# A change to a kernel

A Trainium2 kernel in raw Bass. Each change is traced through the code before it is run; then its result is given, and at the end why.

## The inputs

From the reference program:

~~~python
kernel_name = 'mk_vit_tower_postln_d4_tok_img1024_r4_d58ed1'
~~~

The reference program's inputs, by name, type and shape:

~~~text
x: float32 [32, 3, 96, 96]
L0_tok_W_lin: float32 [256, 768]
L0_tok_b_lin: float32 [256]
L0_tok_class_token: float32 [1, 1, 256]
L0_tok_position_embeddings: float32 [1, 37, 256]
L0_attn_w_attn: float32 [256, 768]
L0_attn_b_attn: float32 [768]
L0_attn_w_proj: float32 [256, 256]
L0_attn_b_proj: float32 [256]
L0_ffn_w1: float32 [1024, 256]
L0_ffn_b1: float32 [1024]
L0_ffn_w2: float32 [256, 1024]
L0_ffn_b2: float32 [256]
L1_attn_Wq: float32 [256, 512]
L1_attn_Wk: float32 [256, 512]
L1_attn_Wv: float32 [256, 512]
L1_attn_Wa: float32 [256, 512]
L1_attn_ba: float32 [512]
L1_attn_Wo: float32 [512, 256]
L1_attn_gamma: float32 [256]
L1_attn_beta: float32 [256]
L1_ffn_w1: float32 [256, 1024]
L1_ffn_b1: float32 [1024]
L1_ffn_w2: float32 [1024, 256]
L1_ffn_b2: float32 [256]
L2_attn_W_qkv: float32 [768, 256]
L2_attn_b_qkv: float32 [768]
L2_attn_W_o: float32 [256, 256]
L2_attn_b_o: float32 [256]
L2_ffn_router_kernel_DE: float32 [256, 8]
L2_ffn_kernel_gating_EDF: float32 [8, 256, 512]
L2_ffn_kernel_up_EDF: float32 [8, 256, 512]
L2_ffn_kernel_down_EFD: float32 [8, 512, 256]
L3_attn_w_down_q: float32 [128, 256]
L3_attn_w_down_kv: float32 [128, 256]
L3_attn_w_up_q: float32 [1024, 128]
L3_attn_w_up_k: float32 [1024, 128]
L3_attn_w_up_v: float32 [1024, 128]
L3_attn_w_out: float32 [256, 1024]
L3_attn_ln_scale: float32 [256]
L3_attn_ln_bias: float32 [256]
L3_ffn_clip_x: float32 [1]
L3_ffn_clip_down: float32 [1]
L3_ffn_w_gate: float32 [704, 256]
L3_ffn_w_up: float32 [704, 256]
L3_ffn_w_down: float32 [256, 704]
~~~

## The kernel

This version passes the check below. Parts that the changes do not touch are left out, as marked.

~~~python
import concourse.bass as bass
from concourse import mybir
from contextlib import ExitStack
F32 = mybir.dt.float32
F32R = mybir.dt.float32r
BF16 = mybir.dt.bfloat16
I32 = mybir.dt.int32
U32 = mybir.dt.uint32
ALU = mybir.AluOpType
ACT = mybir.ActivationFunctionType
AX = mybir.AxisListType
B, T, D = 32, 37, 256
PER = 3
R = PER * T
# ... lines 15 to 30 left out
SUMS = B * T + 128
def after(eng, sem, n):
    if not isinstance(n, int) or n > 0:
        eng.wait_ge(sem, n)
# ... lines 35 to 49 left out
        self.nc, self.dram = nc, dram
        sb = nc.alloc_sbuf_tensor
        self.X = sb("X", [128, NT, D], F32)
# ... lines 53 to 66 left out
        for name, rows, n, small in parts:
# ... lines 68 to 74 left out
class Stage:
    def __init__(self, core, stack, name):
        self.nc, self.stack, self.name, self.all = core.nc, stack, name, []
    def sem(self, name):
# ... lines 79 to 81 left out
    def sems(self, names):
        return [self.sem(n) for n in names.split()]
# ... lines 84 to 91 left out
def load_next(sp, loads, sem):
    for dst, src in loads:
        sp.dma_start(dst, src).then_inc(sem, 16)
# ... lines 95 to 107 left out
def embed(core, weights, tables, mine, next_loads, next_sem):
    nc, X = core.nc, core.X
    nf = 6
    RING = 4
    with ExitStack() as stack:
# ... lines 113 to 117 left out
        patches_in = [st.sem(f"patches_in{n}") for n in range(RING)]
        THIRDS = [slice(0, 2), slice(2, 4), slice(4, 6)]
        w_in = [st.sem(f"w_in{n}") for n in range(len(THIRDS))]
        high, low, w_high, w_low, y_ps, y_done = st.sems("high low w_high w_low y_ps y_done")
        wl, wl_dram = cols(weights["tok_w"], nf, D), cols(core.dram["tok_w"], nf, D)
        with nc.Block() as block:
            @block.sync
            def _(sp):
                for n, c in enumerate(THIRDS):
                    sp.dma_start(wl[:, c], wl_dram[:, c]).then_inc(w_in[n], 16)
                for t in range(NT):
                    after(sp, low, t - RING + 1)
                    sp.dma_start(ring[:, t % RING], core.dram["patches"][t]).then_inc(patches_in[t % RING], 16)
# ... lines 131 to 183 left out
IMGS = 6
UNITS = [(u, list(range(2 * u, min(2 * u + 2, NT))), list(range(IMGS * u, min(IMGS * u + IMGS, B)))) for u in range(-(-B // IMGS))]
NU = len(UNITS)
NP = B // 2
PR = 64 + T
def pairs_of(units):
    return min(3 * units, NP)
def head_of(cq, e):
    return 8 * (cq % 2) + 2 * (cq // 2) + e
def pair_attention(core, name, w, mine, next_loads, next_sem, scale, prep=None, route=None):
    nc, X = core.nc, core.X
# ... lines 195 to 199 left out
    with ExitStack() as stack:
# ... lines 201 to 206 left out
        by_tile = sb("by_tile", [128, 2, 2, 2, 8 * 17])
# ... lines 208 to 212 left out
        OT = sb("OT", [128, 2, B * T])
        xb = sb("xb", [128, 2, 2, D])
        z = sb("z", [128, 2, 2, D])
# ... lines 216 to 224 stand in the diff
        if route:
            rt_ps, rt_done, blank_set, blank_out = st.sems("rt_ps rt_done blank_set blank_out")
# ... lines 227 to 231 left out
        scores = core.psum[:PR, S0:S0 + 4, 0:4 * T].rearrange("p j (h k) -> p j h k", h=4)
        def width(u):
# ... lines 234 to 241 stand in the diff
            @block.sync
            def _(sp):
                load_next(sp, next_loads, next_sem)
                def move_values(u):
                    images, n = UNITS[u][2], len(UNITS[u][1])
                    sp.wait_ge(v_done, u + 1)
                    after(sp, o_ps, pairs_of(u - 1))
# ... lines 249 to 261 stand in the diff
                    sp.wait_ge(blank_set, 1)
                    sp.dma_start(core.dram["expert_sums"][SUMS:SUMS + B * T, :].rearrange("(p n) d -> p n d", p=2 * T),
# ... lines 264 to 273 stand in the diff
                nc.gpsimd.memset(P[:, :, :, T:64], 0.0).then_inc(zeroed, 1)
                nc.gpsimd.memset(V[:], 0.0).then_inc(zeroed, 1)
                if route:
                    nc.gpsimd.memset(blank[:], 0.0).then_inc(blank_set, 1)
                pool.wait_ge(mine[0], mine[1])
                def biased(u):
                    after(pool, z_done, u - 1)
                    for m, t in enumerate(UNITS[u][1]):
                        last = nc.gpsimd.tensor_tensor(xb[:R, u % 2, m], X[:R, t, :], bo, ALU.add)
                    last.then_inc(xb_done, 1)
                def norm(u):
                    p, n = u % 2, len(UNITS[u][1])
# ... lines 286 to 288 left out
                    nc.gpsimd.tensor_tensor(rs[:R, p, 0:n], rs[:R, p, 0:n], core.nhalf[:R, 0:n], ALU.pow)
                    pool.drain()
                    for m, t in enumerate(UNITS[u][1]):
# ... lines 292 to 303 stand in the diff
            @block.scalar
            def _(act):
                act.wait_ge(mine[0], mine[1])
# ... lines 307 to 312 stand in the diff
                                             core.bank(M1)[:, 0:4 * R].rearrange("p (t c r) -> p c t r", t=2, c=KD), ACT.Copy).then_inc(xT_done, 1)
                    else:
                        nc.scalar.activation(xT[:, u % 2, :, 0:2 * T], cols(core.bank(M1)[:, 0:KD * R], KD, R)[:, :, T:R], ACT.Copy).then_inc(xT_done, 1)
                def q_out(u):
                    act.wait_ge(q_ps, u + 1)
                    after(act, s_ps, pairs_of(u - 1))
# ... lines 319 to 321 left out
                    last.then_inc(q_done, 1)
                def k_out(u):
                    act.wait_ge(k_ps, u + 1)
                    act.wait_ge(set_up, 1)
                    after(act, s_ps, pairs_of(u - 1))
# ... lines 327 to 330 left out
                    last.then_inc(k_done, 1)
                def exps(s):
                    act.wait_ge(shifted, s + 1)
                    nc.scalar.activation(P[:PR, s % 2, :, 0:T], P[:PR, s % 2, :, 0:T], ACT.Exp, scale=scale).then_inc(exp_done, 1)
                def p_T(s, half):
                    act.wait_ge(pt_ps, 2 * s + half + 1)
                    after(act, o_ps, s - 1)
                    nc.scalar.activation(PT[:PR, s % 2, 4 * half:4 * half + 4].rearrange("p n (b q) -> p n b q", b=2),
                                         cols(core.bank(PTB)[:PR, 0:512], 4, 128).rearrange("p n (b q) -> p n b q", b=2)[:, :, :, 0:T], ACT.Copy).then_inc(pt_done, 1)
# ... lines 340 to 348 left out
                for s in range(STEPS):
                    u = s // 3
                    if 1 <= s <= NP:
                        p_T(s - 1, 0)
                    if u + 1 < NU and s % 3 == 0:
# ... lines 354 to 360 stand in the diff
                    if s < NP:
                        exps(s)
                    if u + 1 < NU and s % 3 == 0:
                        q_out(u + 1)
                    if route and s == NP:
                        for b in range(ROUTED // 2):
                            act.wait_ge(rt_ps, b + 1)
                            bank = core.bank(M1 if b == 3 else S0 + b)
                            nc.scalar.activation(route.XT[:, :, 2 * b * R:2 * (b + 1) * R].rearrange("p c (t r) -> p c t r", t=2),
# ... lines 370 to 375 left out
            def _(dve):
# ... lines 377 to 382 left out
                nc.vector.memset(by_tile[:], 1.0)
                dve.drain()
                def shift(s):
                    dve.wait_ge(s_ps, s + 1)
# ... lines 387 to 389 left out
                    after(dve, pt_ps, 2 * (s - 1))
                    nc.vector.tensor_tensor(P[:PR, s % 2].rearrange("p (j h) k -> p j h k", j=4)[:, :, :, 0:T], scores,
                                            peaks.unsqueeze(3).broadcast_to([PR, 4, 4, T]), ALU.subtract).then_inc(shifted, 1)
                def normalise(s):
                    o = core.bank(OB)[:PR, 0:272].rearrange("p (c e d) -> p c e d", c=8, e=2)
                    dve.wait_ge(o_ps, s + 1)
# ... lines 396 to 399 left out
                    nc.vector.tensor_tensor(O[:PR, s % 2].rearrange("p c (e d) -> p c e d", e=2),
                                            o[:, :, :, 0:16],
                                            r.unsqueeze(3).broadcast_to([PR, 8, 2, 16]), ALU.mult).then_inc(o_done, 1)
# ... lines 403 to 409 stand in the diff
                                                       bv[:rows].rearrange("p (e c d) -> p e c d", e=2, c=8), ALU.add)
                    last.then_inc(v_done, 1)
                def residual(u):
                    p, n = u % 2, len(UNITS[u][1])
                    dve.wait_ge(y_ps, u + 1)
                    dve.wait_ge(xb_done, u + 1)
                    after(dve, norm_done, u - 1)
# ... lines 417 to 424 left out
                v_out(0)
                dve.wait_ge(zeroed, 1)
                for s in range(STEPS):
                    u = s // 3
                    if s >= 2:
# ... lines 430 to 439 stand in the diff
                    if prep and s == 4:
                        take_maximum(core, prep.peak[:, 1:2], prep.w2).then_inc(pmax_in, 1)
# ... lines 442 to 449 left out
                if prep:
                    dve.wait_ge(norm_done, AHEAD // 2)
                    maximum_of_x(core, core.maxima[:R, 0:1], 0, AHEAD)
                residual(NU - 1)
            @block.tensor
# ... lines 455 to 461 stand in the diff
                                                     core.ident[:R, :R])
                    mm.then_inc(xT_ps, 1)
                def project(u, bank, first, sem):
# ... lines 465 to 469 left out
                    mm.then_inc(sem, 1)
                def q_project(u):
                    pe.wait_ge(xT_done, u + 1)
                    after(pe, z_done, u - 2)
# ... lines 474 to 483 stand in the diff
                                                  wqkv[:, kd, 2 * D:3 * D], start=kd == 0, stop=kd == KD - 1)
                    mm.then_inc(v_ps, 1)
                def score(s):
                    u = s // 3
                    pe.wait_ge(q_done, u + 1)
                    pe.wait_ge(k_done, u + 1)
                    after(pe, shifted, s)
# ... lines 491 to 493 left out
                    for c in range(2):
                        for b in range(2):
                            a = at(2 * s + b)
                            for j in range(4):
                                rows = slice(32 * j, 32 * j + 32)
                                mm = nc.tensor.matmul(core.bank(S0 + j)[64 * b:64 * b + T, 2 * c * T:2 * (c + 1) * T],
                                                      qT[rows, u % 2, c, a:a + T], kT[rows, u % 2, c, :, a:a + T],
                                                      start=False, stop=c == 1)
                    mm.then_inc(s_ps, 1)
                def p_T(s, half):
                    pe.wait_ge(exp_done, s + 1)
                    after(pe, pt_done, 2 * s + half)
                    for i in range(4):
                        cq = 4 * half + i
                        mm = nc.tensor.transpose(core.bank(PTB)[:PR, 128 * i:128 * i + PR],
                                                 P[:PR, s % 2, 2 * cq:2 * cq + 2].rearrange("p e k -> p (e k)")[:, 0:PR], core.ident[:PR, :PR])
# ... lines 510 to 516 stand in the diff
                        pe.wait_ge(pt_done, 2 * s + half + 1)
                        for cq in range(4 * half, 4 * half + 4):
                            for b in range(2):
# ... lines 520 to 523 left out
                    mm.then_inc(o_ps, 1)
                def o_T(s):
                    pe.wait_ge(o_done, s + 1)
# ... lines 527 to 531 left out
                def o_project(u):
                    pe.wait_ge(oT_done, pairs_of(u + 1))
                    pe.wait_ge(q_done, min(u + 3, NU))
                    after(pe, z_done, u)
                    for m, t in enumerate(UNITS[u][1]):
                        first = min(PER * t, B - PER) * T
# ... lines 538 to 541 left out
                def routed_T():
                    pe.wait_ge(shifted, NP)
                    pe.wait_ge(v_done, NU)
                    pe.wait_ge(norm_done, ROUTED // 2)
# ... lines 546 to 552 left out
                def routed_logits(first, last):
                    pe.wait_ge(rt_done, last // 2)
                    pe.wait_ge(next_sem, 16 * len(next_loads))
                    for t in range(first, last):
                        router_logits(core, route.XT, route.router, t)
# ... lines 558 to 560 left out
                v_project(0)
                pe.wait_ge(zeroed, 1)
                pe.wait_ge(set_up, 3)
                for s in range(STEPS):
# ... lines 565 to 567 left out
                    if route and s == NP:
                        routed_T()
                    if 1 <= s <= NP:
                        p_T(s - 1, 0)
                    if u + 1 < NU:
# ... lines 573 to 581 stand in the diff
                        p_T(s - 1, 1)
                    if u + 1 < NU and s % 3 == 0:
# ... lines 584 to 588 left out
                    if route and s == NP:
                        routed_logits(0, ROUTED // 2)
                if route:
                    routed_logits(ROUTED // 2, ROUTED)
                o_project(NU - 1)
        st.clear()
def latent_attention(core, w, mine, next_loads, next_sem, scale, prep, lead):
    nc, X = core.nc, core.X
# ... lines 597 to 600 left out
    with ExitStack() as stack:
# ... lines 602 to 617 left out
        (pvar, x_staged, xT_ps, xT_done, c_ps, c_done, qk_ps, turned, rotated, nat_ps, nat_done, half_ps, s_ps, shifted, exp_done, sum_ready, p_ready,
         pt_ps, pt_done, u_ps, u_done, o_ps, oT_done, y_ps, z_done, var_ready, norm_done, zeroed, gaps_set) = st.sems(
            "pvar x_staged xT_ps xT_done c_ps c_done qk_ps turned rotated nat_ps nat_done half_ps s_ps shifted exp_done sum_ready p_ready "
            "pt_ps pt_done u_ps u_done o_ps oT_done y_ps z_done var_ready norm_done zeroed gaps_set")
# ... lines 622 to 626 left out
        def width(u):
            return len(UNITS[u][2]) * T
        def unit_of(s):
            return s // 3
        def own(img):
            return slice(img % IMGS * T, (img % IMGS + 1) * T)
        TILE_AT = {4: 0, 5: 1, 7: 2, 8: 3, 10: 4, 11: 5, 13: 6, 14: 7, 15: 8, 16: 9}
        def projected(s):
            return sum(at <= s for at in TILE_AT)
        def pairs_for(t):
            return min((PER * t + PER - 1) // 2, NP - 1) + 1
        def turns(s):
            u, k = unit_of(s), s % 3
            return [(u + 1, n) for n in ((0, 1, 2), (3, 4, 5), (6, 7))[k]] if u + 1 < NU else []
        with nc.Block() as block:
# ... lines 642 to 645 left out
            def _(pool):
                def stage(u):
                    n = len(UNITS[u][1])
                    after(pool, xT_ps, u)
# ... lines 650 to 654 left out
                    for m, t in enumerate(UNITS[u][1]):
                        last = nc.gpsimd.tensor_scalar(xin[:R, m], X[:R, t, :], pmv[:R, m, 0:1], prs[:R, m:m + 1], ALU.subtract, ALU.mult)
                    last.then_inc(x_staged, 1)
                def combine(u, n):
                    i, e = NQK * u + n, slice(0, width(u))
                    pool.wait_ge(turned, i + 1)
                    after(pool, s_ps, pairs_of(u - 1))
# ... lines 662 to 668 left out
                def norm(u):
                    p, n = u % 2, len(UNITS[u][1])
# ... lines 671 to 675 left out
                    for m, t in enumerate(UNITS[u][1]):
                        last = nc.gpsimd.tensor_scalar(X[:R, t, :], z[:R, p, m], mv[:R, p, m, 0:1], rs[:R, p, m:m + 1],
                                                       ALU.subtract, ALU.mult)
                    last.then_inc(norm_done, 1)
# ... lines 680 to 699 left out
            def _(act):
                act.wait_ge(mine[0], mine[1])
                def x_T(u):
                    act.wait_ge(xT_ps, u + 1)
# ... lines 704 to 714 left out
                    last.then_inc(xT_done, 1)
# ... lines 716 to 726 left out
                def exps(s):
                    act.wait_ge(shifted, s + 1)
                    nc.scalar.activation(P[:PR, s % 2, :, 0:T], P[:PR, s % 2, :, 0:T], ACT.Exp, scale=scale).then_inc(exp_done, 1)
                def p_T(s, half):
                    act.wait_ge(pt_ps, 2 * s + half + 1)
                    after(act, u_ps, 2 * (s - 1))
                    nc.scalar.activation(PT[:PR, s % 2, 4 * half:4 * half + 4].rearrange("p n (b q) -> p n b q", b=2),
                                         cols(core.bank(PTB)[:PR, 0:512], 4, 128).rearrange("p n (b q) -> p n b q", b=2)[:, :, :, 0:T], ACT.Copy).then_inc(pt_done, 1)
                def o_T(s, half):
                    at = 2 * s % RING * T
                    act.wait_ge(o_ps, 2 * s + half + 1)
# ... lines 738 to 771 left out
            def _(dve):
# ... lines 773 to 790 left out
                def shift(s):
                    dve.wait_ge(s_ps, s + 1)
# ... lines 793 to 796 left out
                    nc.vector.tensor_tensor(P[:PR, s % 2].rearrange("p (j h) k -> p j h k", j=2)[:, :, :, 0:T], scores,
                                            peaks.unsqueeze(3).broadcast_to([PR, 2, 8, T]), ALU.subtract).then_inc(shifted, 1)
                def sums(s):
                    dve.wait_ge(exp_done, s + 1)
# ... lines 801 to 861 left out
                dve.wait_ge(norm_done, AHEAD_L3 // 2)
# ... lines 863 to 865 left out
            def _(pe):
                pe.wait_ge(mine[0], mine[1])
                def x_T(u):
# ... lines 869 to 875 left out
                    mm.then_inc(xT_ps, 1)
                def latents(u):
                    pe.wait_ge(xT_done, u + 1)
# ... lines 879 to 908 left out
                def score(s, rows2):
# ... lines 910 to 914 left out
                    for g in range(4):
                        for b in range(2):
                            for h in range(2):
                                for j in range(2):
                                    rows = slice(64 * rows2 + 32 * j, 64 * rows2 + 32 * j + 32)
# ... lines 920 to 923 left out
                    mm.then_inc(s_ps if rows2 else half_ps, 1)
                def p_T(s, half):
# ... lines 926 to 931 left out
                    mm.then_inc(pt_ps, 1)
                def gather(s, half):
                    pe.wait_ge(pt_done, 2 * s + half + 1)
                    pe.wait_ge(nat_done, s + 1)
                    after(pe, u_done, 2 * s + half)
                    for b in range(2):
                        for e in range(2):
                            rows = slice(64 * e, 64 * e + T)
# ... lines 940 to 942 left out
                def values(s, half):
# ... lines 944 to 950 left out
                    mm.then_inc(o_ps, 1)
# ... lines 952 to 962 left out
                def weights_T(i):
                    s, b, used = prep.ROUNDS[i]
                    pe.wait_ge(p_quantised, 3)
                    if used is None:
                        pe.wait_ge(turned, NQK * NU)
                    elif used < 0:
                        pe.wait_ge(shifted, NP)
                    else:
                        pe.wait_ge(pT_done, used + 1)
                    for dst, src in prep.pieces(i, core.bank(b)):
                        rows = src.shape[0]
# ... lines 974 to 1034 left out
def decay_attention(core, w, mine, next_loads, next_sem):
    nc, X = core.nc, core.X
    nh, hd, DI = 8, 64, 512
    with ExitStack() as stack:
# ... lines 1039 to 1061 left out
        (pvar, x_staged, xT_ps, xT_high, xT_low, q_ps, q_done, k_ps, k_done, n2_ready, rn_ready, v_ps, v_done, a_ps, a_clamped,
         la_high, la_low, e_ps, e_done, qT_ps, qs_done, kT_ps, kT_done, ks_done, s_ps, s_done, oT_ps, oT_done,
         y_ps, z_done, var_ready, rstd_ready, norm_done, set_up, w_high, w_low, mask_turn, rstd_of_first, x_first) = st.sems(
# ... lines 1065 to 1068 left out
        with nc.Block() as block:
# ... lines 1070 to 1105 left out
            def _(act):
# ... lines 1107 to 1109 left out
                def body(i, p):
# ... lines 1111 to 1121 left out
                    if F:
                        act.wait_ge(xT_ps, f + 1)
# ... lines 1124 to 1136 left out
                    if F:
                        act.wait_ge(k_ps, f + 1)
                        after(act, kT_ps, f - 1)
                        after(act, n2_ready, f - 1)
                        nc.scalar.activation(k[:R, pf], core.bank(7)[:R, :], ACT.Copy).then_inc(k_done, 1)
# ... lines 1142 to 1148 left out
                        act.wait_ge(q_ps, f + 1)
                        after(act, qT_ps, f - 1)
                        nc.scalar.activation(q[:R, pf], core.bank(6)[:R, :], ACT.Copy).then_inc(q_done, 1)
                tile_loop(act, body, 4)
            @block.vector
            def _(dve):
# ... lines 1155 to 1174 left out
                def body(i, p):
# ... lines 1176 to 1190 left out
                    if live(i, 4):
                        dve.wait_ge(rstd_ready, n + 1)
                        nc.vector.tensor_scalar(X[:R, n, :], z[:R, pn], mv[:R, pn, 0:1], rs[:R, pn],
                                                ALU.subtract, ALU.mult).then_inc(norm_done, 1)
# ... lines 1195 to 1209 left out
                    if F:
                        dve.wait_ge(k_done, f + 1)
# ... lines 1212 to 1229 left out
                    if F:
                        dve.wait_ge(rn_ready, f + 1)
                        dve.wait_ge(v_ps, f + 1)
                        after(dve, oT_ps, f - 1)
                        nc.vector.tensor_tensor(cols(V[:R, pf], nh, hd), cols(core.bank(7)[:R, :], nh, hd),
                                                n2[:R, pf].unsqueeze(2).broadcast_to([R, nh, hd]), ALU.mult).then_inc(v_done, 1)
                    if G:
                        dve.wait_ge(s_ps, g + 1)
# ... lines 1238 to 1243 left out
            def _(pe):
# ... lines 1245 to 1250 left out
                def body(i, p):
# ... lines 1252 to 1266 left out
                    if F:
# ... lines 1268 to 1272 left out
                        for c in range(KD):
                            mm = nc.tensor.transpose(core.bank(5)[:, c * R:(c + 1) * R].rearrange("p (t i) -> p i t", i=PER),
                                                     xin[:R, pf, c * 128:(c + 1) * 128], core.ident[:R, :R])
                        mm.then_inc(xT_ps, 1)
# ... lines 1277 to 1279 left out
                    if O:
                        pe.wait_ge(v_done, t + 1)
                        pe.wait_ge(s_done, 2 * (t + 1))
                        after(pe, z_done, t)
                        for h in range(nh):
                            po = h % 2 * hd
                            mm = nc.tensor.matmul(core.bank(4)[po:po + hd, h // 2 * R:(h // 2 + 1) * R].rearrange("p (i t) -> p t i", i=PER),
# ... lines 1287 to 1289 left out
                    if G:
                        pe.wait_ge(xT_low, upto(i))
                        pe.wait_ge(k_done, g + 1)
                        transposes(k).then_inc(kT_ps, 1)
                    if F:
                        pe.wait_ge(xT_low, f + 1)
                        after(pe, q_done, f)
                        project(core.bank(6), pf, 0).then_inc(a_ps, 1)
                    if G:
                        pe.wait_ge(kT_done, g + 1)
                        pe.wait_ge(q_done, g + 1)
                        transposes(q).then_inc(qT_ps, 1)
                    if F:
                        after(pe, v_done, f)
                        project(core.bank(7), pf, 1).then_inc(k_ps, 1)
                        pe.wait_ge(a_clamped, f + 1)
                        project(core.bank(6), pf, 2).then_inc(q_ps, 1)
# ... lines 1307 to 1311 left out
                    if F:
                        pe.wait_ge(k_done, f + 1)
                        project(core.bank(7), pf, 3).then_inc(v_ps, 1)
                    if G:
# ... lines 1316 to 1318 left out
                        for b in reversed(range(NBLK)):
                            lo, hi = PER * b * BLOCK, PER * min((b + 1) * BLOCK, T)
# ... lines 1321 to 1325 left out
                        mm.then_inc(s_ps, 1)
# ... lines 1327 to 1333 left out
class GroupNorm:
    def __init__(self, core, st, sb):
        self.core = core
        self.stat, self.mv, self.rs = sb("stat", [128, NT, 6]), sb("mv", [128, NT, 2]), sb("rs", [128, NT, 1])
        self.var_ready, self.rstd_ready, self.norm_done = st.sems("var_ready rstd_ready norm_done")
# ... lines 1339 to 1348 left out
    def norm(self, dve, g):
        t0, k = GROUPS[g]
        dve.wait_ge(self.rstd_ready, g + 1)
        for t in range(t0, t0 + k):
            x = self.core.X[:R, t, :]
            self.core.nc.vector.tensor_scalar(x, x, self.mv[:R, t, 0:1], self.rs[:R, t],
                                              ALU.subtract, ALU.mult).then_inc(self.norm_done, 1)
# ... lines 1356 to 1374 left out
class Route:
    def __init__(self, core, w):
# ... lines 1377 to 1382 stand in the diff
        self.xin = cols(core.areas[0][:, 5888:6400], 2, D)
        self.stat, self.mv, self.rs = sb("stat", [128, 2, 6]), sb("mv", [128, 2, 2]), sb("rs", [128, 2])
class Int8Weights:
    def __init__(self, stack, nc, w):
# ... lines 1387 to 1390 left out
        parts = [slice(0, 1024), slice(1024, 2048)]
        self.quarters = [x[:, p] for x in (self.w1, self.w2) for p in parts]
        self.quantised = [x[:, p] for x in (self.w1q, self.w2q) for p in parts]
class GluWeights:
    I = 704
    CH = [(c * 128, min(128, 704 - c * 128)) for c in range(-(-704 // 128))]
# ... lines 1397 to 1413 left out
    def pieces(self, i, bank):
        out = []
        for n, (kind, b) in enumerate(self.GROUPS_OF[i]):
            for u in range(2):
                c = 2 * b + u
                o, rows = self.CH[c]
                for k in range(KD):
                    at = n * 512 + (u * KD + k) * 128
                    if kind == "d":
                        out.append((bank.bitcast(BF16)[:rows, at:at + 128], self.quantised[2][:, k, o:o + rows]))
# ... lines 1424 to 1426 left out
    def columns(self, i, bank):
        out = []
        for n, (kind, b) in enumerate(self.GROUPS_OF[i]):
            src = bank.bitcast(BF16)[:, n * 512:(n + 1) * 512]
            if kind == "d":
                for u in range(2):
                    rows = self.CH[2 * b + u][1]
                    out.append((self.dT[:rows, 2 * b + u, :], src[:rows, u * D:(u + 1) * D]))
# ... lines 1435 to 1440 left out
    return core.nc.vector.tensor_reduce(out, src, AX.X, ALU.max, apply_absolute_value=True)
def maximum_of_x(core, out, first, last):
    return take_maximum(core, out, core.X[:R, first:last].rearrange("p t d -> p (t d)"))
def group_cols(t0, n):
    return slice(t0 * R, (t0 + n) * R)
def pe_transpose_x(core, pe, XT_ps, src, ident, bf, evacuated, ready=None):
# ... lines 1447 to 1477 left out
def wide_cols(g):
    t0, n = WIDE[g]
    return slice(t0 * R, (t0 + n) * R)
# ... lines 1481 to 1496 left out
    def __init__(self, core, st, sb, groups=GROUPS):
        self.core, self.groups = core, groups
# ... lines 1499 to 1537 left out
    nc, X = core.nc, core.X
# ... lines 1539 to 1705 left out
    nc, X = core.nc, core.X
# ... lines 1707 to 1716 left out
        A = sb("sum", [128, 1, W6])
# ... lines 1718 to 1931 left out
def experts_ffn(core, w, mine, next_loads, next_sem, route, lead):
    nc, X = core.nc, core.X
# ... lines 1934 to 1936 left out
    rows, sums = core.dram["expert_rows"], core.dram["expert_sums"]
    SPLIT = [slice(0, 96), slice(96, R)]
    AGAIN = NT * R - B * T
    WHOLE = NT - 1
    PAIR = [slice(0, 64), slice(64, 128)]
    with ExitStack() as stack:
# ... lines 1943 to 1946 left out
        GATE, UP, DOWN = (slice(n * KD * NF, (n + 1) * KD * NF) for n in range(3))
        area = core.areas[0][:, KD * NEX:]
        XT = route.XT
# ... lines 1950 to 1978 left out
        slot, which = sb("slot", [128, 2, NT]), sb("which", [128, 2, NT])
        ended, owner = cols(W1[:, 0:NH * NEX], NH, NEX), sb("owner", [128, NH])
# ... lines 1981 to 1987 stand in the diff
            "gates_in ups_in downs_in got0 got1 got2 got3 got4 got5 added back0 back1 back2 xt_ps xt_done lg_ps shifted exp_done top_ready top_exp "
            "set_up both_done rank_ps marked tiled placed mark_ps gates_marked gate_ps source_done owner_done target_done lead_var lead_rstd x2_ps x2_done g_ps u_ps silu_done prod_done "
# ... lines 1990 to 1992 left out
        HALVES = [slice(0, 6), slice(6, NT)]
        tail = SplitNorm(core, st, sb, ENDS)
        def by_tile(dram, p, t0, k):
            return dram[t0 * R:(t0 + k) * R, :].rearrange("(t p) d -> p t d", p=R)[p]
# ... lines 1997 to 2008 stand in the diff
                for g, (t0, k) in enumerate(ENDS):
                    whole = min(k, WHOLE - t0)
                    for first in (0, SUMS):
                        table = sums[first:first + B * T, :]
# ... lines 2013 to 2015 left out
                        for p in SPLIT:
                            sp.dma_start(into[p, 0:whole, :], by_tile(table, p, t0, whole)).then_inc(back[g], 16)
                        if whole < k:
                            sp.dma_start(into[:R, whole, :], table[B * T - R:, :]).then_inc(back[g], 16)
            @block.gpsimd
            def _(pool):
# ... lines 2022 to 2027 stand in the diff
                                                 bass.IndirectOffsetOnAxis(ap=source[:, j:j + 1], axis=0)).then_inc(got[j % RING], 16)
# ... lines 2029 to 2034 stand in the diff
                    nc.gpsimd.indirect_dma_start(sums[:, :], bass.IndirectOffsetOnAxis(ap=target[:, j:j + 1], axis=0), Y[:, j % 2, :], None,
                                                 compute_op=ALU.add).then_inc(added, 16)
# ... lines 2037 to 2056 left out
            def _(act):
# ... lines 2058 to 2062 left out
                act.wait_ge(shifted, 1)
                nc.scalar.activation(lg[:R], lg[:R], ACT.Exp)
                nc.scalar.activation(g2[:R], g2[:R], ACT.Exp).then_inc(exp_done, 1)
# ... lines 2066 to 2075 left out
                def second_half(j, part, sem):
                    nc.scalar.activation(W1[:, part], EW[:, owns[j], part], ACT.Copy).then_inc(sem, 1)
# ... lines 2078 to 2101 left out
            def _(dve):
# ... lines 2103 to 2133 left out
                V.memset(both[:AGAIN, WHOLE], 0.0).then_inc(both_done, 1)
                V.tensor_tensor(lg[:R], lg[:R], top[:R, :, 0:1].broadcast_to([R, NT, NEX]), ALU.subtract)
                V.tensor_tensor(g2[:R], top[:R, :, 0:2], top[:R, :, 0:1].broadcast_to([R, NT, 2]), ALU.subtract).then_inc(shifted, 1)
# ... lines 2137 to 2199 left out
                dve.wait_ge(exp_done, 1)
# ... lines 2201 to 2301 left out
            def _(pe):
# ... lines 2303 to 2342 left out
                def half(j, bank, part, sem):
# ... lines 2344 to 2348 left out
                    mm.then_inc(sem, 1)
# ... lines 2350 to 2399 left out
def quantised_glu(core, w, mine, out, prep):
    nc, X = core.nc, core.X
    CH, NC_ = prep.CH, prep.NC
    with ExitStack() as stack:
# ... lines 2404 to 2432 left out
        with nc.Block() as block:
            @block.sync
            def _(sp):
                skip = (NT * PER - B) * T
                for t0, k in ENDS[:ON_ACT]:
                    sp.wait_ge(tail.act_norm, t0 + k)
                    by_row = out[t0 * R:(t0 + k) * R, :].rearrange("(t p) d -> p t d", p=R)
                    for rows in (slice(0, 96), slice(96, R)):
                        sp.dma_start(by_row[rows], X[rows, t0:t0 + k, :]).then_inc(stored, 16)
                sp.wait_ge(tail.dve_norm, 1)
                for rows in (slice(skip, skip + 64), slice(skip + 64, R)):
                    sp.dma_start(out[(NT - 1) * R + rows.start - skip:(NT - 1) * R + rows.stop - skip, :], X[rows, NT - 1, :]).then_inc(stored, 16)
# ... lines 2445 to 2600 left out
def tower(nc, dram, out):
    core = Core(nc, dict(dram, expert_rows=nc.dram_tensor("expert_rows", (B * T, D), F32).ap(),
                         expert_sums=nc.dram_tensor("expert_sums", (2 * SUMS, D), F32).ap()))
    sems = [nc.alloc_semaphore(f"weights_loaded_{n}") for n in range(len(PARTS))]
# ... lines 2605 to 2641 left out
    def row(a, rows=R):
# ... lines 2643 to 2718 left out
def kernel(**inputs):
# ... lines 2720 to 2724 left out
    dram = {n: nc.dram_tensor(n, a.shape, mybir.dt.from_np(a.dtype), kind="ExternalInput").ap() for n, a in arrays.items()}
# ... lines 2726 to 2729 left out
~~~

## The check

Each version is built for the chip and then run in the instruction-level simulator with its race detector on. The run must end, and the outputs must be finite and agree with the reference within bounds. A version can fail by a data race, a semaphore race, a deadlock, NaN or inf, wrong values, a read of memory that it has not written, or a refusal by the build. The simulator fills memory that was never written with NaN and refuses most reads of bytes that still belong to an earlier tile.

## Change 1, to the kernel above

~~~diff
--- before.py
+++ after.py
@@ -216,9 +216,9 @@
         stat, mv, rs = sb("stat", [128, 2, 2, 6]), sb("mv", [128, 2, 2, 2]), sb("rs", [128, 2, 2])
         mask = sb("mask", [128, 4, T], BF16)
         bkm = sb("bkm", [128, 2, 2])
-        (xT_ps, xT_done, q_ps, q_done, k_ps, k_done, v_ps, v_done, v_moved, s_ps, shifted, exp_done, pt_ps, pt_done, o_ps, o_done,
+        (xT_ps, xT_done, q_ps, q_done, k_ps, k_done, v_ps, v_done, even_moved, odd_moved, s_ps, shifted, exp_done, pt_ps, pt_done, o_ps, o_done,
          oT_ps, oT_done, y_ps, z_done, var_ready, norm_done, xb_done, zeroed, set_up) = st.sems(
-            "xT_ps xT_done q_ps q_done k_ps k_done v_ps v_done v_moved s_ps shifted exp_done pt_ps pt_done o_ps o_done "
+            "xT_ps xT_done q_ps q_done k_ps k_done v_ps v_done even_moved odd_moved s_ps shifted exp_done pt_ps pt_done o_ps o_done "
             "oT_ps oT_done y_ps z_done var_ready norm_done xb_done zeroed set_up")
         if prep:
             pmax_in, pmax_out, p_scales, p_scaled = st.sems("pmax_in pmax_out p_scales p_scaled")
@@ -234,8 +234,9 @@
             return len(UNITS[u][2]) * T
         def at(img):
             return (img % IMGS) * T
-        def moves(units):
-            return 16 * sum(2 * min(PER, len(UNITS[u][2])) for u in range(units))
+        v_moved = (even_moved, odd_moved)
+        def moves(u):
+            return 16 * sum(2 * min(PER, len(UNITS[v][2])) for v in range(u % 2, u + 1, 2))
         def rows_of(u):
             return R if len(UNITS[u][1]) == 2 else width(u)
         with nc.Block() as block:
@@ -249,13 +250,7 @@
                     for i in range(min(PER, len(images))):
                         for e in range(2):
                             sp.dma_start(V[64 * e:64 * e + T, u % 2].rearrange("p (m i) e c -> p m i e c", m=2)[:, 0:n, i, e],
-                                         by_tile[i * T:(i + 1) * T, u % 2, 0:n, e]).then_inc(v_moved, 16)
-                def copy_rows(u):
-                    sp.wait_ge(norm_done, u + 1)
-                    for table, sem in (("expert_rows", route.rows_out), ("expert_sums", route.sums_out)):
-                        by_row = core.dram[table][2 * u * R:2 * (u + 1) * R, :].rearrange("(t p) d -> p t d", p=R)
-                        for rows in (slice(0, 96), slice(96, R)):
-                            sp.dma_start(by_row[rows], X[rows, 2 * u:2 * (u + 1), :]).then_inc(sem, 16)
+                                         by_tile[i * T:(i + 1) * T, u % 2, 0:n, e]).then_inc(v_moved[u % 2], 16)
                 sp.wait_ge(zeroed, 2)
                 move_values(0)
                 if route:
@@ -264,10 +259,7 @@
                                  blank[:2 * T].unsqueeze(1).broadcast_to([2 * T, B // 2, D])).then_inc(blank_out, 16)
                 for u in range(1, NU):
                     move_values(u)
-                    if route and u >= 2:
-                        copy_rows(u - 2)
                 if route:
-                    copy_rows(NU - 2)
                     sp.wait_ge(blank_out, 16)
             @block.gpsimd
             def _(pool):
@@ -292,12 +284,20 @@
                         last = nc.gpsimd.tensor_scalar(X[:R, t, :], z[:R, p, m], mv[:R, p, m, 0:1], rs[:R, p, m:m + 1],
                                                        ALU.subtract, ALU.mult)
                     last.then_inc(norm_done, 1)
+                def copy_rows(u):
+                    pool.wait_ge(norm_done, u + 1)
+                    for table, sem in (("expert_rows", route.rows_out), ("expert_sums", route.sums_out)):
+                        by_row = core.dram[table][2 * u * R:2 * (u + 1) * R, :].rearrange("(t p) d -> p t d", p=R)
+                        for rows in (slice(0, 96), slice(96, R)):
+                            pool.dma_start(by_row[rows], X[rows, 2 * u:2 * (u + 1), :]).then_inc(sem, 16)
                 biased(0)
                 biased(1)
                 for u in range(NU):
                     norm(u)
                     if u + 2 < NU:
                         biased(u + 2)
+                    if route and u < NU - 1:
+                        copy_rows(u)
                     if prep and u == 1:
                         pool.wait_ge(pmax_in, 1)
                         nc.gpsimd.partition_all_reduce(prep.top[:], prep.peak[:], 128, bass.bass_isa.ReduceOp.max).then_inc(pmax_out, 1)
@@ -307,6 +307,7 @@
                 def x_T(u):
                     act.wait_ge(xT_ps, u + 1)
                     after(act, v_ps, u - 1)
+                    after(act, k_ps, u - 1)
                     tiles = UNITS[u][1]
                     if len(tiles) == 2:
                         nc.scalar.activation(xT[:, u % 2].rearrange("p c (t r) -> p c t r", t=2),
@@ -354,7 +355,7 @@
                         x_T(u + 1)
                     if s >= 2:
                         o_T(s - 2)
-                    if u + 1 < NU and s % 3 == 1:
+                    if u + 1 < NU and s % 3 == 2:
                         k_out(u + 1)
                     if 1 <= s <= NP:
                         p_T(s - 1, 1)
@@ -403,7 +404,7 @@
                 def v_out(u):
                     n, rows = len(UNITS[u][1]), rows_of(u)
                     dve.wait_ge(v_ps, u + 1)
-                    after(dve, v_moved, moves(u - 1))
+                    after(dve, v_moved[u % 2], moves(u - 2) if u >= 2 else 0)
                     for m in range(n):
                         last = nc.vector.tensor_tensor(by_tile[:rows, u % 2, m].rearrange("p e (c d) -> p e c d", d=17)[:, :, :, 0:16],
                                                        core.bank(M1)[:rows, m * D:(m + 1) * D].rearrange("p (e c d) -> p e c d", e=2, c=8),
@@ -430,10 +431,10 @@
                         normalise(s - 2)
                     if s < NP:
                         shift(s)
+                    if s % 3 == 1 and u + 1 < NU:
+                        v_out(u + 1)
                     if s % 3 == 1 and u >= 1:
                         residual(u - 1)
-                    if s % 3 == 2 and u + 1 < NU:
-                        v_out(u + 1)
                     if prep and s == 3:
                         dve.wait_ge(next_sem, 16 * len(next_loads))
                         take_maximum(core, prep.peak[:, 0:1], prep.w1)
@@ -455,7 +456,8 @@
             def _(pe):
                 pe.wait_ge(mine[0], mine[1])
                 def x_T(u):
-                    after(pe, v_done, u)
+                    after(pe, v_done, min(u, 1))
+                    after(pe, k_done, u if u >= 2 else 0)
                     for m, t in enumerate(UNITS[u][1]):
                         for c in range(KD):
                             mm = nc.tensor.transpose(core.bank(M1)[:, (m * KD + c) * R:(m * KD + c + 1) * R], X[:R, t, c * 128:(c + 1) * 128],
@@ -474,10 +476,11 @@
                     project(u, core.bank(M2), 0, q_ps)
                 def k_project(u):
                     pe.wait_ge(xT_done, u + 1)
+                    after(pe, v_done, u + 1 if u else 0)
                     project(u, k_bank(u), D, k_ps)
                 def v_project(u):
                     rows = rows_of(u)
-                    after(pe, k_done, u + 1 if u else 0)
+                    pe.wait_ge(xT_done, u + 1)
                     for m in range(len(UNITS[u][1])):
                         for kd in range(KD):
                             mm = nc.tensor.matmul(core.bank(M1)[:rows, m * D:(m + 1) * D], xT[:, u % 2, kd, m * R:m * R + rows],
@@ -510,7 +513,7 @@
                     mm.then_inc(pt_ps, 1)
                 def values(s):
                     u = s // 3
-                    pe.wait_ge(v_moved, moves(u + 1))
+                    pe.wait_ge(v_moved[u % 2], moves(u))
                     after(pe, o_done, s)
                     after(pe, oT_done, s)
                     for half in range(2):
@@ -573,9 +576,9 @@
                         if s % 3 == 0:
                             x_T(u + 1)
                         elif s % 3 == 1:
+                            v_project(u + 1)
+                        else:
                             k_project(u + 1)
-                        else:
-                            v_project(u + 1)
                     if s >= 2:
                         o_T(s - 2)
                     if 1 <= s <= NP:
@@ -1377,6 +1380,7 @@
         self.router = cols(w["L2_router"], KD, 8)
         self.XT = cols(core.areas[0][:, KD * 8:KD * 8 + KD * TOK], KD, TOK)
         self.rows_out, self.sums_out = core.nc.alloc_semaphore("rows_out"), core.nc.alloc_semaphore("sums_out")
+        self.rows_last, self.sums_last = core.nc.alloc_semaphore("rows_last"), core.nc.alloc_semaphore("sums_last")
 class Lead:
     def __init__(self, stack, core):
         sb = lambda n, s, d=F32: stack.enter_context(core.nc.sbuf_tensor(f"lead_{n}", s, d))
@@ -1981,7 +1985,7 @@
         expert_of = sb("expert_of", [128, NH], I32)
         mark, empty, wslot = sb("mark", [128, NS]), sb("empty", [128, NS]), sb("wslot", [128, NS])
         source, target = sb("source", [128, NS], U32), sb("target", [128, NS], U32)
-        TABLES = 16 * (2 * (NU - 1) + 1)
+        TABLES = 16 * 2 * (NU - 1)
         (gates_in, ups_in, downs_in, got0, got1, got2, got3, got4, got5, added, back0, back1, back2, xt_ps, xt_done, lg_ps, shifted, exp_done, top_ready, top_exp,
          set_up, both_done, rank_ps, marked, tiled, placed, mark_ps, gates_marked, gate_ps, source_done, owner_done, target_done, lead_var, lead_rstd, x2_ps, x2_done, g_ps, u_ps, silu_done, prod_done,
          ht_ps, ht_done, y_ps, y_done, gate_1, up_1, down_1, held_marked, held_ps) = st.sems(
@@ -1997,12 +2001,12 @@
         with nc.Block() as block:
             @block.sync
             def _(sp):
-                sp.dma_start(rows[WHOLE * R:B * T, :], X[AGAIN:R, WHOLE, :]).then_inc(route.rows_out, 16)
+                sp.dma_start(rows[WHOLE * R:B * T, :], X[AGAIN:R, WHOLE, :]).then_inc(route.rows_last, 16)
                 for n, sem in enumerate((gates_in, ups_in, downs_in)):
                     for e in range(NEX):
                         part = slice(n * KD * NF, (n + 1) * KD * NF)
                         sp.dma_start(EW[:, e, part], core.dram["experts"][e][:, part]).then_inc(sem, 16)
-                sp.dma_start(sums[WHOLE * R:B * T, :], X[AGAIN:R, WHOLE, :]).then_inc(route.sums_out, 16)
+                sp.dma_start(sums[WHOLE * R:B * T, :], X[AGAIN:R, WHOLE, :]).then_inc(route.sums_last, 16)
                 sp.wait_ge(y_done, 2)
                 load_next(sp, next_loads, next_sem)
                 sp.wait_ge(added, 16 * (NS - 2))
@@ -2022,6 +2026,7 @@
                 def gather(j):
                     if j == 0:
                         pool.wait_ge(route.rows_out, TABLES)
+                        pool.wait_ge(route.rows_last, 16)
                         pool.wait_ge(source_done, 1)
                     after(pool, x2_ps, j - (RING - 1))
                     nc.gpsimd.indirect_dma_start(xs[:, j % RING, :], None, rows[:, :],
@@ -2029,6 +2034,7 @@
                 def scatter(j):
                     if j == 0:
                         pool.wait_ge(route.sums_out, TABLES)
+                        pool.wait_ge(route.sums_last, 16)
                         pool.wait_ge(target_done, 1)
                     pool.wait_ge(y_done, j + 1)
                     after(pool, added, 16 * j)
~~~

### Trace

**Step 1, the hunks in order.**
- Semaphore list of `pair_attention`: `v_moved` becomes `even_moved` and `odd_moved`, 25 names to 26.
- `moves(u)`: now sums over units of u's parity up to and including u.
- SP: V moves increment `v_moved[u % 2]`; `copy_rows` leaves SP.
- Pool: gains `copy_rows(u)` for u < NU-1, after `biased(u+2)`.
- ACT: `x_T` also waits `k_ps`; `k_out(u+1)` goes from s%3==1 to s%3==2.
- DVE: `v_out(u+1)` goes from s%3==2 to s%3==1, ahead of `residual(u-1)`; its move wait is per parity.
- PE: new waits in `x_T`, `k_project`, `v_project`, `values`; v and k projections swap steps.
- Route and experts: `rows_last`, `sums_last`, `TABLES`, two added waits.

**Step 2, names and counts.** The string and the tuple both read `v_done even_moved odd_moved s_ps`, so unpacking agrees. B=32 and IMGS=6 give NU=6; R=111 and there are 11 tiles. Units 0 to 4 hold 6 images and 2 tiles; unit 5 holds images 30, 31 and tile 10. `move_values` issues 2*min(3, images) DMAs: 6 each for units 0 to 4, and 4 for unit 5. `moves(0)`=96, `moves(2)`=192, `moves(4)`=288, `moves(1)`=96, `moves(3)`=192, `moves(5)`=256. Even totals 18*16=288 and odd 16*16=256, so each wait is reachable.

**Step 3, can a V wait be met by the wrong increments?** `values(s)` of unit u waits `v_moved[u % 2] >= moves(u)`. The next increments on that parity come from `move_values(u+2)`, which needs `o_ps` >= pairs_of(u+1), all pairs of units up to u. Those come after the wait on PE, so an early completion cannot fill the count. `move_values(u+1)` can now be in flight during `values(3u)`, since v work comes a step earlier, but it increments the other semaphore. In `v_out(u)` the wait is `moves(u-2)`; the next same-parity moves need `v_done` >= u+1, which that `v_out` itself produces. Both waits are exact.

**Step 4, by_tile and V reuse.** `v_out(2)` writes by_tile slot 0, last read by `move_values(0)`; it waits even >= 96, all of that. `v_out(5)` writes slot 1 and waits odd >= 192, moves of units 1 and 3. V slot 0 is rewritten by `move_values(2)` after `o_ps` >= 3, unit 0's values. Closed by those lines.

**Step 5, bank M1 in the new order.** `k_bank` is left out; the old `after(pe, k_done, u + 1 if u else 0)` in `v_project` is consistent with M1 for u >= 1 and another bank for u=0. The sequence per unit is x_T, v, k.
- `x_T(1)` follows v of unit 0: waits `v_done` >= 1.
- `v_project(1)` overwrites the transposes: waits `xT_done` >= 2.
- `k_project(1)` overwrites v: waits `v_done` >= 2.
- `x_T(2)` overwrites k of unit 1: waits `k_done` >= 2.
- The middle trip u=3: `xT_done` 4, `v_done` 4, then `x_T(4)` waits `k_done` 4.
- The last, `k_project(5)` at s=14, waits `v_done` 6.

Each TensorE write thus follows the evacuation of the previous contents, so neither a collision nor an overwrite remains. The Trainium skill's PSUM page makes an access by two engines to one bank and quadrant at once an error, so this order is needed, and it stands.

**Step 6, does `routed_T` miss the new last user of M1?** It waits `v_done` >= NU, formerly the last evacuation of M1. Now `k_out(5)` reads M1 last, and `routed_T` has no `k_done` wait among its printed lines. However `score(15)` belongs to unit 5 and executes `pe.wait_ge(k_done, 6)` earlier on the same PE queue, and `routed_T` also waits `shifted` >= 16, which depends on that score. The order is there transitively.

**Step 7, xT slots.** ACT's `x_T(u)` rewrites xT[u%2], read by unit u-2. Now k is the last reader: `after(act, k_ps, u - 1)` covers `k_project(u-2)`, `v_ps` covers v. `q_project(u-2)` is issued earlier on PE, and the tensor-engine page states matmuls complete in program order. For u=2 it needs `k_ps` >= 1, from the prologue.

**Step 8, deadlock, middle trip u=2 (s=6, 7, 8).** At s=6 PE `x_T(3)` needs `k_done` 3, from ACT `k_out(2)` at s=5. That needs `k_ps` 3 (PE at s=5, before `o_T(3)`) and `s_ps` >= 3. ACT reaches it after `o_T(3)`, whose transposes PE issues in s=5. At s=7 PE `v_project(3)` needs `xT_done` 4, given by ACT in s=6. DVE at s=7 runs `normalise(5)`, `shift(7)`, `v_out(3)`, and only then `residual(1)`. `v_out(3)` needs `v_ps` 4, issued before PE's `o_T(5)`, so it does not depend on the later residual. At s=8 `k_project(3)` needs `v_done` 4, already reachable from s=7. ACT `k_out(3)` at s=8 then serves `score(9)`. For the end, `k_out(5)` at s=14 precedes `score(15)`. Placing `v_out` before `residual(u-1)` creates no reverse wait: residual needs `y_ps`, and no printed wait of `v_project` names `z_done`. The exact place of `values` and `o_project` in the PE step is left out. No cycle appears in the printed lines.

**Step 9, startup.** `k_project(0)` has `after(pe, v_done, 0)`, no wait, so it does not wait on the later `v_project(0)`. `v_project(0)` waits `xT_done` 1. `v_out(0)` uses `moves(u - 2) if u >= 2 else 0`, no wait.

**Step 10, `copy_rows` on Pool.** It issues plain DMAs from SBUF X to DRAM, legal on the GpSimd queue with no cast or transpose. `pool.wait_ge(norm_done, u + 1)` precedes them; `norm(u)` is earlier on the same queue, so the wait cannot hang, and it orders the last tensor_scalar's completion before the DMA read. X tiles 2u and 2u+1 are not rewritten by the later `norm` calls. The DRAM rows 0 to 1109 do not overlap the blanks at SUMS and beyond.

**Step 11, table counts.** Pool issues 2 DMAs per table for u=0..4, so 10*16=160, and `TABLES`=16*2*5=160. The last rows, 1110 to 1183, now have their own semaphores, waited at 16 before the first gather and the first scatter. Each wait therefore needs the full sum of its semaphore, so no partial completion can satisfy it. SP's later reads of `sums` follow `added`, raised by scatters that came after both waits. Other uses of `rows_out` in left-out lines cannot be seen.

**Step 12, k slots and space.** `k_out(u)` keeps `after(act, s_ps, pairs_of(u - 1))`, which frees kT[u%2]; moving it later only relaxes this. No SBUF is added. Three more semaphores are a small growth against the 256 on the core, of which some are reserved.

**Step 13, weighing.** No fault was found. The riskiest new access is `x_T(u)` and then `routed_T` overwriting M1 after k; it is closed by `after(pe, k_done, u if u >= 2 else 0)` and by the `k_done` wait in `score(15)`. What remains open is the hidden `k_bank` and the hidden PE loop lines. The forecast is a pass.

Verdict before the run: it passes the check (chance of passing: 87 in 100).

### Result

The version passed the check. It also gave the right result on a Trainium2 chip.

## Why change 1 passed

A near version failed with a semaphore race:

~~~text
SemaphoreRace: SP (I-474) increments semaphore 130:L0_v_moved from 96 to 112 and is not ordered after PE (I-1194)'s wait for it >= 96, which can be met by SP (I-467) (incremented it to 16), SP (I-468) (incremented it to 32), SP (I-469) (incremented it to 48), SP (I-470) (incremented it to 64), SP (I-471) (incremented it to 80), SP (I-472) (incremented it to 96) and also by SP (I-468) (incremented it to 32), SP (I-469) (incremented it to 48), SP (I-470) (incremented it to 64), SP (I-471) (incremented it to 80), SP (I-472) (incremented it to 96) and this update: on hardware the wait may pass after either.
~~~

From that version to this one (the hunks that bear on the fault; 5 others are left out):

~~~diff
--- before.py
+++ after.py
@@ -217,7 +217,7 @@
         mask = sb("mask", [128, 4, T], BF16)
         bkm = sb("bkm", [128, 2, 2])
-        (xT_ps, xT_done, q_ps, q_done, k_ps, k_done, v_ps, v_done, v_moved, s_ps, shifted, exp_done, pt_ps, pt_done, o_ps, o_done,
+        (xT_ps, xT_done, q_ps, q_done, k_ps, k_done, v_ps, v_done, even_moved, odd_moved, s_ps, shifted, exp_done, pt_ps, pt_done, o_ps, o_done,
          oT_ps, oT_done, y_ps, z_done, var_ready, norm_done, xb_done, zeroed, set_up) = st.sems(
-            "xT_ps xT_done q_ps q_done k_ps k_done v_ps v_done v_moved s_ps shifted exp_done pt_ps pt_done o_ps o_done "
+            "xT_ps xT_done q_ps q_done k_ps k_done v_ps v_done even_moved odd_moved s_ps shifted exp_done pt_ps pt_done o_ps o_done "
             "oT_ps oT_done y_ps z_done var_ready norm_done xb_done zeroed set_up")
         if prep:
@@ -235,6 +235,7 @@
         def at(img):
             return (img % IMGS) * T
-        def moves(units):
-            return 16 * sum(2 * min(PER, len(UNITS[u][2])) for u in range(units))
+        v_moved = (even_moved, odd_moved)
+        def moves(u):
+            return 16 * sum(2 * min(PER, len(UNITS[v][2])) for v in range(u % 2, u + 1, 2))
         def rows_of(u):
             return R if len(UNITS[u][1]) == 2 else width(u)
@@ -250,5 +251,5 @@
                         for e in range(2):
                             sp.dma_start(V[64 * e:64 * e + T, u % 2].rearrange("p (m i) e c -> p m i e c", m=2)[:, 0:n, i, e],
-                                         by_tile[i * T:(i + 1) * T, u % 2, 0:n, e]).then_inc(v_moved, 16)
+                                         by_tile[i * T:(i + 1) * T, u % 2, 0:n, e]).then_inc(v_moved[u % 2], 16)
                 sp.wait_ge(zeroed, 2)
                 move_values(0)
@@ -404,5 +405,5 @@
                     n, rows = len(UNITS[u][1]), rows_of(u)
                     dve.wait_ge(v_ps, u + 1)
-                    after(dve, v_moved, moves(u - 1))
+                    after(dve, v_moved[u % 2], moves(u - 2) if u >= 2 else 0)
                     for m in range(n):
                         last = nc.vector.tensor_tensor(by_tile[:rows, u % 2, m].rearrange("p e (c d) -> p e c d", d=17)[:, :, :, 0:16],
@@ -513,5 +514,5 @@
                 def values(s):
                     u = s // 3
-                    pe.wait_ge(v_moved, moves(u + 1))
+                    pe.wait_ge(v_moved[u % 2], moves(u))
                     after(pe, o_done, s)
                     after(pe, oT_done, s)
~~~

The change was most likely to break at the V moves' completion count. `v_project(u + 1)` now runs at s % 3 == 1 and DVE's `v_out(u + 1)` follows in the same step. `move_values(1)` may therefore be issued while PE's `values(0)` still waits for `move_values(0)`.

The near version kept one `v_moved`. Its message shows PE's wait for 96 met either by I-467 to I-472, the six moves of unit 0, or by I-468 to I-472 plus I-474 (16 to 96 and 96 to 112). I-474 is likely the first move of unit 1. The wait could then pass with one V row block of unit 0 missing.

The rule is in the message and in the Trainium skill's DMA page: DMAs in flight on one semaphore can fill each other's count, so a wait for only a part of their total can pass early; the page's cure is one semaphore per in-flight slot.

`.then_inc(v_moved[u % 2], 16)` separates the two units, and `pe.wait_ge(v_moved[u % 2], moves(u))` asks for 96 of even increments only. The next even increments come from `move_values(2)`, held by `after(sp, o_ps, pairs_of(u - 1))`, here `o_ps` >= 3, which follows `values(0)` to `values(2)` on PE.

The base kernel likely was safe because `v_project(1)` stood at s = 2, after `values(0)`'s wait; the `values` call is left out.

The trace in hindsight. Step 3 decided it: it saw `move_values(u+1)` in flight during `values(3u)` and closed it by the other semaphore and by `o_ps`. That is the race of the near version. Recounted: 288 and 256 V increments, 160 for `TABLES`, and 96 for the first wait all hold. Step 13 ranked M1 as riskiest, while the near run broke at the V count; M1's order was argued from an unseen `k_bank`, and step 8 from partly hidden loops. The pass settles both doubts for this version: no bank race and no deadlock appeared.

To carry over. When a change lets a later batch of DMAs start before the wait on an earlier batch has passed, check whether both raise one semaphore. If they do, find what holds the later batch back, or confirm that each slot has its own semaphore and its own count.
